# A change to a kernel

A Trainium2 kernel in raw Bass. Each change is traced through the code before it is run; then its result is given, and at the end why.

## The inputs

From the reference program:

~~~python
kernel_name = 'mk_decoder_preln_d1_seqx_r8_4970b2'
~~~

The reference program's inputs, by name, type and shape:

~~~text
x: float32 [4, 256, 256]
ctx_1024: float32 [4, 256, 128]
L0_attn_Wq: float32 [2048, 256]
L0_attn_Wk: float32 [512, 256]
L0_attn_Wv: float32 [512, 256]
L0_attn_Wo: float32 [256, 2048]
L0_xattn_in_proj_w: float32 [256, 128]
L0_xattn_conv_w: float32 [256, 4]
L0_xattn_conv_b: float32 [256]
L0_xattn_x_proj_w: float32 [40, 256]
L0_xattn_dt_proj_w: float32 [256, 8]
L0_xattn_dt_proj_b: float32 [256]
L0_xattn_A_log: float32 [256, 16]
L0_xattn_D: float32 [256]
L0_ffn_wq_gate: int32 [704, 256]
L0_ffn_s_gate: float32 [704]
L0_ffn_wq_up: int32 [704, 256]
L0_ffn_s_up: float32 [704]
L0_ffn_wq_down: int32 [256, 704]
L0_ffn_s_down: float32 [256]
~~~

## The kernel

This version passes the check below. Parts that the changes do not touch are left out, as marked.

~~~python
from contextlib import ExitStack
import numpy as np
import concourse.bass as bass
from concourse import mybir
F32 = mybir.dt.float32
BF16 = mybir.dt.bfloat16
F16 = mybir.dt.float16
I32 = mybir.dt.int32
ALU = mybir.AluOpType
ACT = mybir.ActivationFunctionType
AX = mybir.AxisListType
P = 128
B, S, HID = 4, 256, 256
H, KVH, HD = 32, 8, 64
GRP = H // KVH
TB = S // P
KT = HID // P
UNITS = B * KVH
# ... lines 19 to 21 left out
GROUPS = UNITS // KG
NS = 16
DM = 128
DI = 256
EB = DI // P
DC = 4
DR = 8
XR = DR + 2 * NS
L = B * S
HF = 704
HT = -(-HF // P)
HP = [min(P, HF - P * i) for i in range(HT)]
# ... lines 34 to 45 stand in the diff
    for u in range(UNITS):
        if u % KG == 1 and u // KG + 1 < GROUPS:
            order.append(("k", u // KG + 1))
        if u % KG == 2 and u // KG + 1 < GROUPS:
            order.append(("v", u // KG + 1))
        if u + 3 < UNITS:
            order.append(("q", u + 3))
    return order
FILLS = fill_order()
FILL_AT = {f: i for i, f in enumerate(FILLS)}
ROPES = [f for f in FILLS if f[0] != "v"]
# ... lines 57 to 65 stand in the diff
    with ctx:
        def sb(name, shape, dt=F32):
            return ctx.enter_context(nc.sbuf_tensor(name, shape, dt))
        def sem(name):
            return ctx.enter_context(nc.semaphore(name))
        LAST = B - 1
# ... lines 72 to 75 left out
        wgu_i = sb("wgu_i", [P, KT, HF], I32)
        wgu = sb("wgu", [P, 2, KT, HF], F16)
        wdn_i = sb("wdn_i", [P, HT, HID], I32)
        wdn = wdn_i[:].bitcast(F32)
        sgu = sb("sgu", [P, 2, HT])
        sdn = sb("sdn", [P, HID])
        cos_s = sb("cos_s", [P, 2, S])
        sin_s = sb("sin_s", [P, 2, S])
        xs = sb("xs", [P, B * TB, HID])
        x1 = sb("x1", [P, B * TB, HID])
        xt_all = sb("xt_all", [P, KT, L])
        stats = sb("stats", [P, B * TB, 6])
        mv = sb("mv", [P, B * TB, 2])
        rstd = sb("rstd", [P, B * TB])
# ... lines 90 to 112 left out
        par = sb("par", [P, EB, NPAR])
        a_neg = sb("a_neg", [P, EB, NS])
        a_exp = sb("a_exp", [P, EB, NS])
# ... lines 116 to 118 left out
        delta = sb("delta", [P, EB, L])
        du = sb("du", [P, EB, L])
        y = sb("y", [P, EB, L])
        decay = sb("decay", [P, 2, L])
        state = sb("state", [P, 2, L])
        bc = sb("bc", [P, 2, 2, L])
        ctxs = bc[:, 0, 0, :]
        u_s = bc[:, 1, :, :]
# ... lines 127 to 129 left out
        wide_later = x1[:, LAST * TB:B * TB, :].rearrange("p t n -> p (t n)").rearrange("p (c k) -> p c k", k=HD)
# ... lines 131 to 139 left out
        hid_t = prob1[:].rearrange("p a b s -> p (a b s)")[:, 0:HT * S].rearrange(
            "p (h s) -> p h s", h=HT)
        ps_so = ctx.enter_context(nc.psum_tensor("ps_so", [P, 4, 512], F32))
        ps_s, ps_o = ps_so[:, 0:3, :], ps_so[:, 3, :]
        ps_r = ctx.enter_context(nc.psum_tensor("ps_r", [P, 2, 512], F32))
        ps_p = ctx.enter_context(nc.psum_tensor("ps_p", [P, 2, 512], F32))
        ssm_in, tab_in, ffn_in = (sem(n) for n in ("ssm_in", "tab_in", "ffn_in"))
        wo_in = [sem(f"wo_in{g}") for g in range(KVH)]
        x_in = [sem("x_in0"), sem("x_in1")]
        wq_in = [sem(f"wq_in{g}") for g in range(KVH)]
        wk_in = [sem(f"wk_in{j}") for j in range(2)]
        wv_in = sem("wv_in")
        q_sp = [sem(f"q_sp{r}") for r in range(2)]
# ... lines 153 to 158 left out
        up_in = sem("up_in")
        act_warm = sem("act_warm")
        ctx_in, par_in = sem("ctx_in"), sem("par_in")
        bc_out, bc_in0, bc_in1, out_done = (sem(n) for n in ("bc_out", "bc_in0", "bc_in1", "out_done"))
        bc_in = [bc_in0, bc_in1]
        consts = sem("consts")
        ln_stat, ln_rstd, ln_x = sem("ln_stat"), sem("ln_rstd"), sem("ln_x")
        xt_ps, xt_sb = sem("xt_ps"), sem("xt_sb")
        v_chain, p_chain = sem("v_chain"), sem("p_chain")
        inp_ps, tap_done, conv_done, u_done = sem("inp_ps"), sem("tap_done"), sem("conv_done"), sem("u_done")
        xdbl_ps, xdbl_sb, dt_ps, dt_v = sem("xdbl_ps"), sem("xdbl_sb"), sem("dt_ps"), sem("dt_v")
        sp_e, sp_w, sp_l, a_done = sem("sp_e"), sem("sp_w"), sem("sp_l"), sem("a_done")
        sp_c = sem("sp_c")
        ssm_ready = sem("ssm_ready")
# ... lines 173 to 183 left out
        exp_done = sem("exp_done")
        attn_copied = sem("attn_copied")
        rope_add = sem("rope_add")
# ... lines 187 to 192 stand in the diff
        x1_done = sem("x1_done")
        st1_done = sem("st1_done")
# ... lines 195 to 201 left out
        wq_done = sem("wq_done")
# ... lines 203 to 240 left out
        def _(sp):
            sp.dma_start(xs[:, 0:TB, :], x[0:S, :].rearrange("(t p) n -> p t n", p=P)).then_inc(x_in[0], 16)
            with nc.allow_non_contiguous_dma(reason="weights by the halves of a head, once"):
# ... lines 244 to 254 left out
                sp.dma_start(xproj[:], xproj_t.rearrange("(e p) n -> p e n", p=P)).then_inc(ssm_in, 16)
                sp.dma_start(dtproj[:], dtproj_t).then_inc(ssm_in, 16)
            def double_k(j):
                sp.wait_ge(k_sp[j % 2], k_sp_due(j))
                sp.wait_ge(k_pool[j % 2], 16 * k_moves * (j // 2 + 1))
                i = 0 if j else 1
                sp.dma_start(kt[HD:P, j % 2, i:, :], kt[0:HD, j % 2, i:, :]).then_inc(k_in[j % 2], 16)
# ... lines 262 to 271 left out
            move_q(sp, 1, range(GRP // 2), q_sp)
            with nc.allow_non_contiguous_dma(reason="weights by the halves of a head, once"):
                load_wk(1)
            for u in range(UNITS):
                if u + 2 < UNITS:
                    move_q(sp, u + 2, range(GRP // 2), q_sp)
                if u % KG == 2 and u // KG + 1 < GROUPS:
                    double_k(u // KG + 1)
                if u < 3:
                    load_wq(sp, 5 + u)
                if u == 1:
                    sp.wait_ge(xdbl_sb, 2)
                    sp.dma_start(bc_scratch, xdbl[DR:XR, :]).then_inc(bc_out, 16)
# ... lines 285 to 297 stand in the diff
                sp.wait_ge(res_done, b + 1)
                sp.dma_start(out[b, :, :].rearrange("(t p) n -> p t n", p=P),
                             x1[:, b * TB:(b + 1) * TB, :]).then_inc(out_done, 16)
            sp.wait_ge(out_done, 16 * B)
        @block.gpsimd
        def _(pool):
# ... lines 304 to 315 left out
            def ln_rstds(lo, hi, step):
                r = rstd[:, lo * TB:hi * TB]
                pool.wait_ge(ln_stat, hi * TB)
                nc.gpsimd.tensor_scalar(r, mv[:, lo * TB:hi * TB, 1], EPS, 1.0, ALU.add, ALU.mult).then_inc(p_chain, 1)
                pool.wait_ge(p_chain, step)
                nc.gpsimd.tensor_tensor(r, r, half[:, lo * TB:hi * TB], ALU.pow).then_inc(ln_rstd, 1)
            ln_rstds(0, 1, 1)
            def add_rope(f):
# ... lines 324 to 334 stand in the diff
            move_q(nc.gpsimd, 0, range(GRP // 2, GRP), q_pool)
# ... lines 336 to 342 stand in the diff
                nc.gpsimd.tensor_scalar(r, mv1[:, lo * TB:hi * TB, 1], EPS, 1.0, ALU.add, ALU.mult
                                        ).then_inc(p_chain, 1)
# ... lines 345 to 361 stand in the diff
                nc.gpsimd.tensor_tensor(rstd2[:], mv2[:, :, 1], eps[:], ALU.add).then_inc(p_chain, 1)
                pool.wait_ge(p_chain, b + (4 if b < 2 else 5))
# ... lines 364 to 366 left out
            x1_rstd(LAST, B, 6)
# ... lines 368 to 370 left out
        def _(act):
# ... lines 372 to 378 left out
            def exps(u, part):
                act.wait_ge(nmax_done, u * 3 + 3 - part)
                r = u % 2
                for k in range(GRP if part == 0 else 2):
# ... lines 383 to 389 left out
                    nc.scalar.activation(o, i, ACT.Exp, bias=nmax[:, r, c:c + 1],
                                         accum_out=rsum[:, r, GRP + head:GRP + head + 1]).then_inc(exp_done, 1)
            def copy_pt(u, fill):
                act.wait_ge(pt_done, u * 3 + fill + 1)
                nc.scalar.activation(pt[:, fill, :], ps_r[:, fill % 2, :], ACT.Copy).then_inc(pt_copied, 1)
            def widen(u):
# ... lines 396 to 398 left out
                nc.scalar.activation(rwide(u), rinv[:, u % 2, :].rearrange("p (c k) -> p c k", k=1).to_broadcast(
                    [P, 2 * GRP, HD]), ACT.Copy).then_inc(wide_done, 1)
            def copy_rep(u):
                act.wait_ge(rep_done, u + 1)
# ... lines 403 to 416 stand in the diff
                if 1 <= u <= 4:
                    for g in (2 * u - 2, 2 * u - 1):
                        nc.scalar.dma_start(wo[:, 2 * g:2 * g + 2, :], wo_t[2 * g * P:(2 * g + 2) * P, :].rearrange(
                            "(k p) n -> p k n", p=P)).then_inc(wo_in[g], 16)
                elif u in (5, 6):
                    nc.scalar.dma_start(wgu_i[:, u - 5, :], wgate_t[(u - 5) * P:(u - 4) * P, :]).then_inc(ffn_in, 16)
                elif u == 7:
                    nc.scalar.dma_start(wdn_i[:, 0:HT - 1, :], wdown_t[0:full, :].rearrange("(k p) n -> p k n", p=P)
                                        ).then_inc(ffn_in, 16)
                elif u == 8:
                    nc.scalar.dma_start(wdn_i[0:HP[-1], HT - 1, :], wdown_t[full:HF, :]).then_inc(ffn_in, 16)
                    nc.scalar.dma_start(sdn[:], s_down.rearrange("(a n) -> a n", a=1).to_broadcast([P, HID])
                                        ).then_inc(ffn_in, 16)
                elif u in (9, 10):
                    i, v = (0, s_gate) if u == 9 else (1, s_up)
                    with nc.allow_non_contiguous_dma(reason="704 scales, once"):
                        nc.scalar.dma_start(sgu[:, i, 0:HT - 1], v[0:full].rearrange("(k p) -> p k", p=P)
                                            ).then_inc(ffn_in, 16)
                        nc.scalar.dma_start(sgu[0:HP[-1], i, HT - 1:HT], v[full:HF].rearrange("(p k) -> p k", k=1)
                                            ).then_inc(ffn_in, 16)
                elif u in (13, 14):
                    act.wait_ge(wq_done, 1)
                    nc.scalar.dma_start(wgu_i[:, u - 13, :], wup_t[(u - 13) * P:(u - 12) * P, :]).then_inc(up_in, 16)
            nc.scalar.dma_start(inproj[:], inproj_t).then_inc(ctx_in, 16)
            nc.scalar.dma_start(ctxs, ctx_t).then_inc(ctx_in, 16)
            nc.scalar.dma_start(cos_raw, cos_t[:, 0:P].rearrange("(t p) n -> p t n", p=P)).then_inc(tab_in, 16)
            with nc.allow_non_contiguous_dma(reason="the sines of the upper halves, once"):
                pick = sin_t[:, 0:2 * P].rearrange("(t p) (h two i) -> t two p h i", p=P, two=2, i=HALF)
                for t in range(TB):
                    nc.scalar.dma_start(sin_raw[:, t, :].rearrange("p (h i) -> p h i", i=HALF), pick[t, 1]
                                        ).then_inc(tab_in, 16)
            nc.scalar.dma_start(par[:], ssm_par.rearrange("(e p) n -> p e n", p=P)).then_inc(par_in, 16)
            nc.scalar.dma_start(xs[:, TB:B * TB, :], x[S:L, :].rearrange("(t p) n -> p t n", p=P)).then_inc(x_in[1], 16)
# ... lines 450 to 457 left out
            def copy_xt(b):
                act.wait_ge(xt_ps, b + 1)
                src = ps_r[:, 0, :] if b == 0 else ps_p[:, 1, :]
                nc.scalar.activation(xt_all[:, :, b * S:(b + 1) * S], src.rearrange("p (k s) -> p k s", k=KT), ACT.Copy
                                     ).then_inc(xt_sb, 1)
            def silu_u(e):
                act.wait_ge(conv_done, (DC - 1) * (e + 1))
                nc.scalar.activation(u_s[:, e, :], du[:, e, :], ACT.Silu).then_inc(u_done, 1)
# ... lines 466 to 468 left out
            for c in range(2):
                nc.scalar.activation(cos_s[:, c, :], ps_p[:, 1, 0:S], ACT.Copy).then_inc(tab_sb, 1)
                nc.scalar.activation(sin_s[:, c, :], ps_p[:, 1, S:2 * S], ACT.Copy, scale=2.0 * c - 1.0
# ... lines 472 to 477 left out
            for part in (2, 1, 0):
                exps(0, part)
            for i in range(2):
                act.wait_ge(xdbl_ps, i + 1)
                nc.scalar.activation(xdbl[:, i * 512:(i + 1) * 512], ps_p[0:XR, i, :], ACT.Copy
# ... lines 483 to 522 stand in the diff
                    silu_z(0)
            def silu_z(b):
                if b:
                    act.wait_ge(gz_done, b)
                for t in range(TB):
                    i = b * TB + t
                    nc.scalar.activation(sz[:, t, :], x1[:, i, :], ACT.Silu, bias=nmr1[:, i:i + 1],
                                         scale=rstd1[:, i:i + 1]).then_inc(sz_done, 1)
            def copy_x2t(b):
                act.wait_ge(x2t_ps, b + 1)
                nc.scalar.activation(xh2_t[:, 0, :, :], ps_r[:, 1, :].rearrange("p (k s) -> p k s", k=KT),
                                     ACT.Copy).then_inc(x2t_sb, 1)
            def gates(b):
                for i in range(HT):
                    act.wait_ge(gu_ps, b * HT + i + 1)
                    if b or i >= 2:
                        act.wait_ge(hid_done, b * HT + i - 1)
                    m = HP[i]
                    nc.scalar.activation(gate[0:m, i % 2, :], ps_s[0:m, i % 3, 0:S], ACT.Silu,
                                         scale=sgu[0:m, 0, i:i + 1]).then_inc(gate_done, 1)
            def ffn(b):
                if b + 2 < B:
                    if b + 2 == LAST:
# ... lines 546 to 548 left out
                if b < LAST:
                    copy_x2t(b + 1)
            for u in range(UNITS):
                unit(u)
            silu_z(1)
            copy_x2t(0)
            act.wait_ge(ffn_in, 16 * 9)
            for b in range(B):
                ffn(b)
        @block.vector
        def _(dve):
            chain = [0]
            def then(ins):
                chain[0] += 1
                ins.then_inc(v_chain, 1)
                dve.wait_ge(v_chain, chain[0])
            dve.sem_inc(x1_done, 1)
            def ln_stats(lo, hi):
                for i in range(lo * TB, hi * TB):
                    nc.vector.bn_stats(stats[:, i, :], xs[:, i, :]).then_inc(v_chain, 1)
                chain[0] += (hi - lo) * TB
                dve.wait_ge(v_chain, chain[0])
                for i in range(lo * TB, hi * TB):
                    nc.vector.bn_aggr(mv[:, i, :], stats[:, i, :]).then_inc(ln_stat, 1)
            def ln_apply(lo, hi, step):
                dve.wait_ge(ln_rstd, step)
                dve.wait_ge(ln_stat, hi * TB)
                for i in range(lo * TB, hi * TB):
                    nc.vector.tensor_scalar(x1[:, i, :], xs[:, i, :], mv[:, i, 0:1], rstd[:, i:i + 1],
                                            ALU.subtract, ALU.mult).then_inc(ln_x, 1)
            dve.wait_ge(x_in[0], 16)
            ln_stats(0, 1)
            ln_apply(0, 1, 1)
            def rope(f):
# ... lines 583 to 597 left out
                if f[0] == "q":
                    nc.vector.tensor_tensor(rc[:, r % 2, :, :], ps, cos_s[:], ALU.mult).then_inc(rope_mul, 1)
                    nc.vector.tensor_tensor(rs[:], ps[:, ::-1, :], sin_s[:], ALU.mult).then_inc(rope_mul, 1)
# ... lines 601 to 605 left out
            def negmax(u):
                for part in (2, 1, 0):
                    dve.wait_ge(score_done, u * 3 + 3 - part)
# ... lines 609 to 617 left out
            def convolve(e, lags):
# ... lines 619 to 622 left out
                for lag in lags:
                    if lag > 1:
                        dve.wait_ge(conv_done, (DC - 1) * e + lag - 1)
                    nc.vector.scalar_tensor_tensor(acc[:, :, lag:], src[:, :, 0:S - lag],
                                                   par[:, e, DC - 1 - lag:DC - lag], acc[:, :, lag:],
                                                   ALU.mult, ALU.add).then_inc(conv_done, 1)
            def add_dt(i):
                e, h = divmod(i, 2)
                dve.wait_ge(dt_ps, i + 1)
                nc.vector.tensor_scalar(delta[:, e, h * 512:(h + 1) * 512], ps_p[:, 1, :],
                                        par[:, e, DC + 1:DC + 2], None, ALU.add).then_inc(dt_v, 1)
# ... lines 634 to 637 left out
            rope(("q", 0))
            convolve(0, range(2, DC))
# ... lines 640 to 690 stand in the diff
                dve.wait_ge(rep_copied, u + 1)
                if b:
                    dve.wait_ge(wo_done, u - KVH + 1)
                nc.vector.tensor_tensor(attn_t[:, 2 * g:2 * g + 2, :], ps_o[:].rearrange("p (k s) -> p k s", k=2),
                                        rep_s[:, u % 2, :].rearrange("p (k s) -> p k s", k=2), ALU.mult
                                        ).then_inc(attn_copied, 1)
            def add_attention(b):
# ... lines 698 to 716 stand in the diff
                    nc.vector.bn_stats(stats[:, i, :], x1[:, i, :]).then_inc(v_chain, 1)
                chain[0] += (hi - lo) * TB
                dve.wait_ge(v_chain, chain[0])
                for i in range(lo * TB, hi * TB):
                    nc.vector.bn_aggr(mv1[:, i, :], stats[:, i, :]).then_inc(st1_done, 1)
            def x1_nmr(lo, hi, step):
                dve.wait_ge(r1_done, step)
                nc.vector.scalar_tensor_tensor(nmr1[:, lo * TB:hi * TB], mv1[:, lo * TB:hi * TB, 0], -1.0,
# ... lines 725 to 774 stand in the diff
                nc.vector.tensor_tensor(gz, y[:, :, b * S:(b + 1) * S], sz, ALU.mult).then_inc(gz_done, 1)
            def sum_x2(b):
                dve.wait_ge(gt_ps, b + 1)
                nc.vector.tensor_tensor(xs[:, b * TB:(b + 1) * TB, :],
                                        ps_r[:, 0, :].rearrange("p (t n) -> p t n", t=TB),
                                        x1[:, b * TB:(b + 1) * TB, :], ALU.add).then_inc(x2_done, 1)
                dve.wait_ge(x1_done, 2)
                dve.wait_ge(x2_done, b + 1)
                for t in range(TB):
                    nc.vector.bn_stats(stats[:, t, :], xs[:, b * TB + t, :]).then_inc(bn2_done, 1)
# ... lines 785 to 788 left out
            def norm_x2(b):
                dve.wait_ge(r2_done, b + 1)
                dve.wait_ge(st2_done, b * TB + TB)
                for t in range(TB):
                    nc.vector.tensor_scalar(xh2[:, t, :], xs[:, b * TB + t, :], mv2[:, t, 0:1],
                                            rstd2[:, t:t + 1], ALU.subtract, ALU.mult).then_inc(xh2_done, 1)
            def split_x2(b):
                dve.wait_ge(x2t_sb, b + 1)
                nc.vector.tensor_tensor(xh2_t[:, 1, :, :], ps_r[:, 1, :].rearrange("p (k s) -> p k s", k=KT),
                                        xh2_t[:, 0, :, :], ALU.subtract).then_inc(x2lo_done, 1)
            def hidden(b, i):
                m = HP[i]
                dve.wait_ge(gate_done, b * HT + i + 1)
                if i == 0 and b:
                    dve.wait_ge(dn_ps, b * TB)
                nc.vector.scalar_tensor_tensor(hid_t[0:m, i, :], ps_s[0:m, i % 3, S:2 * S],
                                               sgu[0:m, 1, i:i + 1], gate[0:m, i % 2, :],
                                               ALU.mult, ALU.mult).then_inc(hid_done, 1)
            def result(b):
                dve.wait_ge(dn_ps, b * TB + TB)
                nc.vector.tensor_tensor(x1[:, b * TB:(b + 1) * TB, :], ps_p[:, :, 0:HID],
                                        xs[:, b * TB:(b + 1) * TB, :], ALU.add).then_inc(res_done, 1)
            def ffn(b):
                for i in range(HT):
# ... lines 813 to 815 left out
                    if i == 2 and b == 0:
                        x1_stats(LAST, B)
                    if i == 3 and b + 2 < B:
                        gate_z(b + 2)
                if b < LAST:
# ... lines 821 to 823 left out
                if b == 0:
                    x1_nmr(LAST, B, 3)
                result(b)
# ... lines 827 to 834 stand in the diff
            scale_attn(UNITS - 1)
            gate_z(1)
            split_x2(0)
            sum_x2(1)
            add_attention(LAST)
# ... lines 840 to 842 left out
        def _(pe):
            pe.wait_ge(consts, 8)
            def transpose_x(b):
                o = ps_r[:, 0, :] if b == 0 else ps_p[:, 1, :]
                pe.wait_ge(ln_x, TB * (b + 1))
                if b == 1:
                    pe.wait_ge(dt_v, 2 * EB)
                elif b:
                    pe.wait_ge(xt_sb, b)
                for k in range(KT):
                    for t in range(TB):
                        last = nc.tensor.transpose(o[:, k * S + t * P:k * S + (t + 1) * P],
                                                   x1[:, b * TB + t, k * P:(k + 1) * P], ident[:])
                last.then_inc(xt_ps, 1)
# ... lines 857 to 861 left out
            def project_dt(i):
                e, h = divmod(i, 2)
                pe.wait_ge(xdbl_sb, 2)
                if i:
                    pe.wait_ge(dt_v, i)
                nc.tensor.matmul(ps_p[:, 1, :], dtproj[:, e * P:(e + 1) * P], xdbl[0:DR, h * 512:(h + 1) * 512],
                                 start=True, stop=True).then_inc(dt_ps, 1)
            def fill(f):
                kind, i = f
                at, bank = FILL_AT[f], fill_bank(f)
# ... lines 872 to 899 left out
            def scores(u):
# ... lines 901 to 908 left out
                def dot(bank, col, h, t, keys, start=False):
                    lo = (h % 2) * HD
# ... lines 911 to 920 left out
                if u == 0:
                    pe.wait_ge(conv_done, EB * (DC - 1))
# ... lines 923 to 1004 left out
            pe.wait_ge(tab_in, 16 * (1 + TB))
# ... lines 1006 to 1015 left out
            pe.wait_ge(ssm_in, 32)
            pe.wait_ge(u_done, EB)
            pe.wait_ge(rope_mul, 6)
            pe.wait_ge(v_copied, 1)
            for h in range(2):
                for e in range(EB):
                    last = nc.tensor.matmul(ps_p[0:XR, h, :], xproj[:, e, :], u_s[:, e, h * 512:(h + 1) * 512],
                                            start=(e == 0), stop=(e == EB - 1))
                last.then_inc(xdbl_ps, 1)
            fill(("q", 2))
            def unit(u):
                transpose_p(u, 0)
# ... lines 1028 to 1035 stand in the diff
                    project_dt(1)
                if u % KG == 1 and u // KG + 1 < GROUPS:
                    fill(("k", u // KG + 1))
                if u % KG == 2 and u // KG + 1 < GROUPS:
# ... lines 1040 to 1051 stand in the diff
                pe.wait_ge(gz_done, b + 1)
                if b == 0:
                    pe.wait_ge(pt_copied, 3 * UNITS)
                else:
                    pe.wait_ge(x2_done, b)
                for lt in range(TB):
                    for et in range(EB):
# ... lines 1059 to 1061 left out
            def transpose_x2(b):
# ... lines 1063 to 1065 left out
                else:
                    pe.wait_ge(rep_copied, UNITS)
# ... lines 1068 to 1072 left out
            def gate_up(b, tiles):
                pe.wait_ge(x2lo_done, b + 1)
                for i in tiles:
                    m = HP[i]
                    if b or i >= 3:
                        pe.wait_ge(hid_done, b * HT + i - 2)
# ... lines 1079 to 1086 left out
            def down(b):
# ... lines 1088 to 1091 left out
                for t in range(TB):
                    tiles = range(HT) if t == 0 else (HT - 1, *range(HT - 1))
                    for n, i in enumerate(tiles):
                        m = HP[i]
                        if t == 0:
                            pe.wait_ge(hid_done, b * HT + i + 1)
# ... lines 1098 to 1108 left out
            for u in range(UNITS - 1):
                unit(u)
            transpose_p(UNITS - 1, 0)
            transpose_p(UNITS - 1, 1)
            out_project((LAST, 6))
            transpose_p(UNITS - 1, 2)
            replicate(UNITS - 1)
            transpose_gz(0)
            values(UNITS - 1)
# ... lines 1118 to 1124 stand in the diff
           L0_xattn_conv_b, L0_xattn_x_proj_w, L0_xattn_dt_proj_w, L0_xattn_dt_proj_b, L0_xattn_A_log,
           L0_xattn_D, L0_ffn_wq_gate, L0_ffn_s_gate, L0_ffn_wq_up, L0_ffn_s_up, L0_ffn_wq_down,
           L0_ffn_s_down):
# ... lines 1128 to 1132 left out
    scale = np.repeat(np.array([HD ** -0.5] * GRP + [1.0], np.float32), HD)
    cos_t = (np.tile(cos, (1, 2 * (GRP + 1))) * scale).astype(np.float32)
    sin_t = (np.tile(np.concatenate([-sin, sin], 1), (1, GRP + 1)) * scale).astype(np.float32)
# ... lines 1136 to 1165 left out
~~~

## The check

Each version is built for the chip and then run in the instruction-level simulator with its race detector on. The run must end, and the outputs must be finite and agree with the reference within bounds. A version can fail by a data race, a semaphore race, a deadlock, NaN or inf, wrong values, a read of memory that it has not written, or a refusal by the build. The simulator fills memory that was never written with NaN and refuses most reads of bytes that still belong to an earlier tile.

## Change 1, to the kernel above

~~~diff
--- before.py
+++ after.py
@@ -34,12 +34,14 @@
 EPS = 1e-5
 ZERO_POINT = 128.0
 MASKED = -3.0e38
-TWICE = (10, 14, 18, 22, 25, 26)
-SCANS = [0 if u < 5 or u == UNITS - 1 else 2 if u in TWICE else 1 for u in range(UNITS)]
+FIRST_SCAN = 3
+HALVES = [0 if u < FIRST_SCAN or u == UNITS - 1 else 3 if u in (4, 6, 10, 14, 18, 22, 26, 28) else 2
+          for u in range(UNITS)]
 WO_LAG = 4
 WO_PAIRS = {8 * b + g + WO_LAG: ((b, g),) for b in range(B - 1) for g in range(KVH)}
 WO_PAIRS.update({UNITS - 4 + i: ((B - 1, 2 * i), (B - 1, 2 * i + 1)) for i in range(3)})
-DOWN_AT = (12, 16, 19, 20, 23, 24)
+DOWN_AT = {9: (0,), 13: (1,), 21: (2,), 29: (3,), 30: (4, 5)}
+X1_STATS_AT = {17: 0, 25: 1, 29: 2}
 NPAR = DC + 3 + NS
 def fill_order():
     order = [("k", 0), ("q", 0), ("q", 1), ("v", 0), ("q", 2)]
@@ -57,9 +59,37 @@
 ROPE_AT = {f: i for i, f in enumerate(ROPES)}
 def fill_bank(f):
     return FILL_AT[f] % 2 if FILL_AT[f] < 4 else 0
-def scans(u):
-    at = sum(SCANS[:u])
-    return range(at, at + SCANS[u])
+def plan_scans():
+    v = 2 * NS
+    order = [(i, h) for i in range(v - 2) for h in range(2)] + [(i, h) for h in range(2) for i in (v - 2, v - 1)]
+    plan, at = [], 0
+    for n in HALVES:
+        steps = []
+        for i, h in order[at:at + n]:
+            if h and steps and steps[-1] == (i, 0, 1):
+                steps[-1] = (i, 0, 2)
+            else:
+                steps.append((i, h, h + 1))
+        plan.append(steps)
+        at += n
+    return plan
+SCANS = plan_scans()
+STEPS = [s for steps in SCANS for s in steps]
+STEP_AT = {(v, h): i for i, (v, lo, hi) in enumerate(STEPS) for h in range(lo, hi)}
+def lead_scans(u):
+    return SCANS[u] if HALVES[u] < 3 else SCANS[u][:1]
+def more_scans(u):
+    return SCANS[u][len(lead_scans(u)):]
+def sums_after(u):
+    done = []
+    for v, lo, hi in SCANS[u]:
+        if v >= 2 * NS - 2:
+            done.append((v, lo, hi))
+        elif hi == 2:
+            done.append((v, 0, 2))
+    return done
+def sums_before(v, lo):
+    return v // 2 + (lo if v >= 2 * NS - 2 else 0)
 def decoder_layer(nc, x, ctx_t, wqkv_t, wo_t, cos_t, sin_t, inproj_t, ssm_par, xproj_t, dtproj_t,
                   wgate_t, wup_t, wdown_t, s_gate, s_up, s_down, bc_scratch, out):
     ctx = ExitStack()
@@ -187,6 +217,8 @@
         wide_done, rep_done, rep_copied = sem("wide_done"), sem("rep_done"), sem("rep_copied")
         decay_done = sem("decay_done")
         decay_free = sem("decay_free")
+        scan_done = sem("scan_done")
+        down_done = sem("down_done")
         drive_done = sem("drive_done")
         hc_done = sem("hc_done")
         y_sum = [sem(f"y_sum{e}") for e in range(EB)]
@@ -285,13 +317,13 @@
                 if u == 2:
                     sp.wait_ge(bc_out, 16)
                     load_bc(0)
-                for v in scans(u - 1) if u else ():
+                for v, lo, hi in sums_after(u - 1) if u else ():
                     if v % 2 == 1 and v // 2 + 2 < NS:
-                        sp.wait_ge(hc_done, v + 1)
+                        sp.wait_ge(hc_done, STEP_AT[v, 1] + 1)
                         load_bc(v // 2 + 2)
                 if u % KG == 1 and u // KG + 1 < GROUPS:
                     move_k(sp, u // KG + 1, range(KG // 2), k_sp)
-                if u == 4:
+                if u == 3:
                     sp.wait_ge(ssm_ready, 5)
                     load_bc(1)
             for b in range(B):
@@ -324,11 +356,18 @@
                 r = ROPE_AT[f]
                 pool.wait_ge(rope_mul, 2 * (r + 1))
                 nc.gpsimd.tensor_tensor(rc[:, r % 2, :, :], rc[:, r % 2, :, :], rs[:], ALU.add).then_inc(rope_add, 1)
-            def add_y(v):
-                pool.wait_ge(hc_done, v + 1)
-                if v >= 2:
-                    pool.wait_ge(y_sum[v % 2], 16 * (v // 2))
-                nc.gpsimd.dma_start(y[:, v % 2, :], state[:, v % 2, :], accum_op=ALU.add).then_inc(y_sum[v % 2], 16)
+            def add_y(v, lo, hi):
+                pool.wait_ge(hc_done, STEP_AT[v, hi - 1] + 1)
+                if sums_before(v, lo):
+                    pool.wait_ge(y_sum[v % 2], 16 * sums_before(v, lo))
+                cols = slice(lo * L // 2, hi * L // 2)
+                nc.gpsimd.dma_start(y[:, v % 2, cols], state[:, v % 2, cols], accum_op=ALU.add
+                                    ).then_inc(y_sum[v % 2], 16)
+            def ln_apply(b):
+                pool.wait_ge(ln_rstd, 2)
+                for i in range(b * TB, (b + 1) * TB):
+                    nc.gpsimd.tensor_scalar(x1[:, i, :], xs[:, i, :], mv[:, i, 0:1], rstd[:, i:i + 1],
+                                            ALU.subtract, ALU.mult).then_inc(ln_x, 1)
             add_rope(("k", 0))
             move_first_k(nc.gpsimd, 1)
             add_rope(("q", 0))
@@ -336,7 +375,6 @@
             move_k(nc.gpsimd, 0, range(KG // 2, KG), k_pool)
             add_rope(("q", 1))
             move_q(nc.gpsimd, 1, range(GRP // 2, GRP), q_pool)
-            ln_rstds(1, B, 2)
             def x1_rstd(lo, hi, step):
                 r = rstd1[:, lo * TB:hi * TB]
                 pool.wait_ge(st1_done, hi * TB)
@@ -345,17 +383,24 @@
                 pool.wait_ge(p_chain, step)
                 nc.gpsimd.tensor_tensor(r, r, half[:, lo * TB:hi * TB], ALU.pow).then_inc(r1_done, 1)
             for u in range(UNITS):
-                for v in scans(u - 1)[:1] if u else ():
-                    add_y(v)
+                for v, lo, hi in sums_after(u - 1)[:1] if u else ():
+                    add_y(v, lo, hi)
                 if u + 2 < UNITS:
                     add_rope(("q", u + 2))
                     move_q(nc.gpsimd, u + 2, range(GRP // 2, GRP), q_pool)
-                for v in scans(u - 1)[1:] if u else ():
-                    add_y(v)
+                for v, lo, hi in sums_after(u - 1)[1:] if u else ():
+                    add_y(v, lo, hi)
+                if u == 0:
+                    ln_rstds(1, B, 2)
+                if u == 1:
+                    ln_apply(1)
+                    ln_apply(2)
+                if u == 2:
+                    ln_apply(3)
                 if u % KG == 1 and u // KG + 1 < GROUPS:
                     add_rope(("k", u // KG + 1))
                     move_k(nc.gpsimd, u // KG + 1, range(KG // 2, KG), k_pool)
-                if u == UNITS - 3:
+                if u == UNITS - 2:
                     x1_rstd(0, LAST, 3)
             def ffn_rstd(b):
                 pool.wait_ge(st2_done, b * TB + TB)
@@ -403,14 +448,17 @@
                 if u >= 2:
                     act.wait_ge(attn_copied, u - 1)
                 nc.scalar.activation(rep_s[:, u % 2, :], ps_r[:, 1, :], ACT.Copy).then_inc(rep_copied, 1)
-            def decays(v):
+            def decays(v, lo, hi):
                 if v == 0:
                     act.wait_ge(ssm_ready, 5)
-                    act.wait_ge(bc_out, 16)
-                act.wait_ge(decay_free, v + 1)
+                if v < 2:
+                    act.wait_ge(decay_free, v + 1)
+                else:
+                    act.wait_ge(scan_done, STEP_AT[v - 2, hi - 1] + 1)
+                part = slice(lo * B // 2, hi * B // 2)
                 nc.scalar.activation(
-                    decay[:, v % 2, :].rearrange("p (b s) -> p b s", b=B)[:, :, 1:],
-                    delta[:, v % 2, :].rearrange("p (b s) -> p b s", b=B)[:, :, 1:],
+                    decay[:, v % 2, :].rearrange("p (b s) -> p b s", b=B)[:, part, 1:],
+                    delta[:, v % 2, :].rearrange("p (b s) -> p b s", b=B)[:, part, 1:],
                     ACT.Exp, scale=a_neg[:, v % 2, v // 2:v // 2 + 1]).then_inc(decay_done, 1)
             full = P * (HT - 1)
             def load_weights(u):
@@ -483,40 +531,57 @@
                                      ).then_inc(xdbl_sb, 1)
             widen(0)
             nc.scalar.activation(a_exp[:], par[:, :, DC + 3:], ACT.Exp).then_inc(a_done, 1)
-            def prepare_scan(u):
-                if u < EB:
-                    e = u
-                    act.wait_ge(dt_v, 2 * (e + 1))
-                    nc.scalar.activation(decay[:, e, :], delta[:, e, :], ACT.Abs).then_inc(sp_e, 1)
-                    act.wait_ge(sp_e, 2 * e + 1)
-                    nc.scalar.activation(decay[:, e, :], decay[:, e, :], ACT.Exp, scale=-1.0).then_inc(sp_e, 1)
-                if u == EB:
-                    for e in range(EB):
-                        act.wait_ge(sp_w, e + 1)
-                        nc.scalar.activation(y[:, e, :], state[:, e, :], ACT.Ln).then_inc(sp_l, 1)
+            def exp_delta(e):
+                act.wait_ge(dt_v, 2 * (e + 1))
+                nc.scalar.activation(decay[:, e, :], delta[:, e, :], ACT.Abs).then_inc(sp_e, 1)
+                act.wait_ge(sp_e, 2 * e + 1)
+                nc.scalar.activation(decay[:, e, :], decay[:, e, :], ACT.Exp, scale=-1.0).then_inc(sp_e, 1)
+            def one_plus(e):
+                act.wait_ge(sp_e, 2 * e + 2)
+                nc.scalar.activation(state[:, e, :], decay[:, e, :], ACT.Copy, bias=1.0).then_inc(sp_w, 1)
+            def logs(e):
+                act.wait_ge(sp_w, e + 1)
+                nc.scalar.activation(y[:, e, :], state[:, e, :], ACT.Ln).then_inc(sp_l, 1)
+            def dequantise(i):
+                act.wait_ge(up_in if i else ffn_in, 16 * (2 if i else 9))
+                nc.scalar.activation(wgu[:, i, :, :], wgu_i[:], ACT.Copy, bias=-ZERO_POINT).then_inc(wq_done, 1)
             def unit(u):
                 nxt = u + 1 < UNITS
                 copy_pt(u, 0)
                 copy_pt(u, 1)
-                for v in scans(u)[:1]:
-                    decays(v)
+                for v, lo, hi in lead_scans(u):
+                    decays(v, lo, hi)
+                if u == 1:
+                    exp_delta(1)
                 if nxt:
                     exps(u + 1, 2)
                 copy_pt(u, 2)
                 copy_rep(u)
+                if u == 3:
+                    copy_xt(2)
                 if nxt:
                     exps(u + 1, 1)
                     exps(u + 1, 0)
                 if u % KG == 2 and u // KG + 1 < GROUPS:
                     copy_v(u // KG + 1)
+                if u == 0:
+                    exp_delta(0)
                 if nxt:
                     widen(u + 1)
-                for v in scans(u)[1:]:
-                    decays(v)
-                if 1 <= u < B:
-                    copy_xt(u)
-                if u <= EB:
-                    prepare_scan(u)
+                for v, lo, hi in more_scans(u):
+                    decays(v, lo, hi)
+                if u == 0:
+                    one_plus(0)
+                if u == 1:
+                    one_plus(1)
+                    logs(0)
+                    logs(1)
+                if u == 2:
+                    copy_xt(1)
+                if u == 3:
+                    copy_xt(3)
+                if u in (11, 15):
+                    dequantise((11, 15).index(u))
                 load_weights(u)
                 if u == UNITS - 2:
                     act.wait_ge(r1_done, 2)
@@ -640,51 +705,46 @@
             convolve(1, range(1, DC))
             rope(("q", 1))
             negmax(0)
-            dve.wait_ge(x_in[1], 16)
-            ln_stats(1, B)
-            ln_apply(1, B, 2)
             reciprocals(0)
-            def prepare_scan(g):
-                if g == 1:
-                    dve.wait_ge(a_done, 1)
-                    nc.vector.tensor_scalar(a_neg[:], a_exp[:], -1.0, None, ALU.mult).then_inc(ssm_ready, 1)
-                if g in (1, 2):
-                    e = g - 1
-                    dve.wait_ge(sp_e, 2 * (e + 1))
-                    nc.vector.tensor_scalar(state[:, e, :], decay[:, e, :], 1.0, None, ALU.add).then_inc(sp_w, 1)
-                    dve.wait_ge(sp_w, e + 1)
-                    nc.vector.scalar_tensor_tensor(decay[:, e, :], state[:, e, :], 1.0, decay[:, e, :],
-                                                   ALU.subtract, ALU.subtract).then_inc(sp_c, 1)
-                if g >= 3:
-                    e = g - 3
-                    dve.wait_ge(sp_c, e + 1)
-                    dve.wait_ge(sp_l, e + 1)
-                    then(nc.vector.tensor_tensor(y[:, e, :], y[:, e, :], decay[:, e, :], ALU.subtract))
-                    then(nc.vector.scalar_tensor_tensor(delta[:, e, :], delta[:, e, :], 0.0, y[:, e, :],
-                                                        ALU.max, ALU.add))
-                    dve.wait_ge(u_done, e + 1)
-                    nc.vector.tensor_tensor(du[:, e, :], delta[:, e, :], u_s[:, e, :], ALU.mult
-                                            ).then_inc(ssm_ready, 1)
-                    nc.vector.tensor_scalar(y[:, e, :], u_s[:, e, :], par[:, e, DC + 2:DC + 3], None, ALU.mult
-                                            ).then_inc(ssm_ready, 1)
-                    nc.vector.memset(decay[:, e, :].rearrange("p (b s) -> p b s", b=B)[:, :, 0:1], 0.0
-                                     ).then_inc(decay_free, 1)
-            def drive(v):
-                n = v // 2
+            def soften(e):
+                dve.wait_ge(sp_w, e + 1)
+                dve.wait_ge(sp_e, 2 * (e + 1))
+                then(nc.vector.scalar_tensor_tensor(decay[:, e, :], state[:, e, :], 1.0, decay[:, e, :],
+                                                    ALU.subtract, ALU.subtract))
+                then(nc.vector.scalar_tensor_tensor(delta[:, e, :], delta[:, e, :], 0.0, decay[:, e, :],
+                                                    ALU.max, ALU.subtract))
+            def finish_delta(e):
+                dve.wait_ge(sp_l, e + 1)
+                then(nc.vector.tensor_tensor(delta[:, e, :], delta[:, e, :], y[:, e, :], ALU.add))
+                dve.wait_ge(u_done, e + 1)
+                nc.vector.tensor_tensor(du[:, e, :], delta[:, e, :], u_s[:, e, :], ALU.mult
+                                        ).then_inc(ssm_ready, 1)
+                nc.vector.tensor_scalar(y[:, e, :], u_s[:, e, :], par[:, e, DC + 2:DC + 3], None, ALU.mult
+                                        ).then_inc(ssm_ready, 1)
+                nc.vector.memset(decay[:, e, :].rearrange("p (b s) -> p b s", b=B)[:, :, 0:1], 0.0
+                                 ).then_inc(decay_free, 1)
+            def columns(lo, hi):
+                return slice(lo * L // 2, hi * L // 2)
+            def drive(v, lo, hi):
+                n, cols = v // 2, columns(lo, hi)
+                if v == 0:
+                    dve.wait_ge(ssm_ready, 5)
                 dve.wait_ge(bc_in[n % 2], (n // 2 + 1) * 32)
                 if v >= 2:
                     dve.wait_ge(y_sum[v % 2], 16 * (v // 2))
-                nc.vector.tensor_tensor(state[:, v % 2, :], du[:, v % 2, :], bc[:, n % 2, 0, :], ALU.mult
+                nc.vector.tensor_tensor(state[:, v % 2, cols], du[:, v % 2, cols], bc[:, n % 2, 0, cols], ALU.mult
                                         ).then_inc(drive_done, 1)
-            def scan(v):
-                dve.wait_ge(drive_done, v + 1)
-                dve.wait_ge(decay_done, v + 1)
-                nc.vector.tensor_tensor_scan(state[:, v % 2, :], decay[:, v % 2, :], state[:, v % 2, :], 0.0,
-                                             ALU.mult, ALU.add).then_inc(decay_free, 1)
-            def times_c(v):
-                dve.wait_ge(decay_free, v + 3)
-                nc.vector.tensor_tensor(state[:, v % 2, :], state[:, v % 2, :], bc[:, (v // 2) % 2, 1, :], ALU.mult
-                                        ).then_inc(hc_done, 1)
+            def scan(v, lo, hi):
+                cols = columns(lo, hi)
+                dve.wait_ge(drive_done, STEP_AT[v, lo] + 1)
+                dve.wait_ge(decay_done, STEP_AT[v, lo] + 1)
+                nc.vector.tensor_tensor_scan(state[:, v % 2, cols], decay[:, v % 2, cols], state[:, v % 2, cols], 0.0,
+                                             ALU.mult, ALU.add).then_inc(scan_done, 1)
+            def times_c(v, lo, hi):
+                cols = columns(lo, hi)
+                dve.wait_ge(scan_done, STEP_AT[v, lo] + 1)
+                nc.vector.tensor_tensor(state[:, v % 2, cols], state[:, v % 2, cols], bc[:, (v // 2) % 2, 1, cols],
+                                        ALU.mult).then_inc(hc_done, 1)
             def scale_attn(u):
                 b, g = divmod(u, KVH)
                 dve.wait_ge(pv_done, u + 1)
@@ -698,19 +758,11 @@
                 dve.wait_ge(wo_done, KVH * (b + 1))
                 nc.vector.tensor_tensor(x1[:, b * TB:(b + 1) * TB, :], ps_p[:, 1, :].rearrange("p (t n) -> p t n", t=TB),
                                         xs[:, b * TB:(b + 1) * TB, :], ALU.add).then_inc(x1_done, 1)
-            def dequantise_gate():
-                dve.wait_ge(ffn_in, 16 * 9)
-                nc.vector.tensor_scalar(wgu[:, 0, :, :], wgu_i[:], ZERO_POINT, None, ALU.subtract
-                                        ).then_inc(wq_done, 1)
-            def dequantise_up():
-                dve.wait_ge(up_in, 32)
-                nc.vector.tensor_scalar(wgu[:, 1, :, :], wgu_i[:], ZERO_POINT, None, ALU.subtract
-                                        ).then_inc(wq_done, 1)
             def dequantise_down(i):
                 m = HP[i]
                 dve.wait_ge(ffn_in, 16 * 9)
                 nc.vector.scalar_tensor_tensor(wdn[0:m, i, :], wdn_i[0:m, i, :], ZERO_POINT,
-                                               sdn[0:m, :], ALU.subtract, ALU.mult).then_inc(wq_done, 1)
+                                               sdn[0:m, :], ALU.subtract, ALU.mult).then_inc(down_done, 1)
             def x1_stats(lo, hi):
                 dve.wait_ge(x1_done, 1 + hi)
                 for i in range(lo * TB, hi * TB):
@@ -725,50 +777,54 @@
                                                rstd1[:, lo * TB:hi * TB], ALU.mult, ALU.mult
                                                ).then_inc(r1_done, 1)
             def unit(u):
-                todo = scans(u)
                 if u >= KVH + WO_LAG and u % KVH == WO_LAG:
                     add_attention(u // KVH - 1)
                 if u + 2 < UNITS:
                     rope(("q", u + 2))
                 if u == 0:
                     add_dt(0)
-                if u == 1:
-                    add_dt(3)
                 if u:
                     scale_attn(u - 1)
                 if u + 1 < UNITS:
                     negmax(u + 1)
                 if u == 0:
                     add_dt(1)
+                    dve.wait_ge(x_in[1], 16)
+                    ln_stats(1, B)
                     add_dt(2)
-                if 1 <= u < 5:
-                    prepare_scan(u)
-                for v in todo[:1]:
-                    drive(v)
-                    scan(v)
+                if u == 1:
+                    dve.wait_ge(a_done, 1)
+                    nc.vector.tensor_scalar(a_neg[:], a_exp[:], -1.0, None, ALU.mult).then_inc(ssm_ready, 1)
+                if u in (1, 2):
+                    soften(u - 1)
+                for v, lo, hi in lead_scans(u):
+                    drive(v, lo, hi)
+                for v, lo, hi in lead_scans(u):
+                    scan(v, lo, hi)
                 if u % KG == 1 and u // KG + 1 < GROUPS:
                     rope(("k", u // KG + 1))
                 if u + 1 < UNITS:
                     reciprocals(u + 1)
-                for v in todo[:1]:
-                    times_c(v)
-                for v in todo[1:]:
-                    drive(v)
-                    scan(v)
-                    times_c(v)
-                if u == 11:
-                    dequantise_gate()
-                if u == 15:
-                    dequantise_up()
-                if u in DOWN_AT:
-                    dequantise_down(DOWN_AT.index(u))
-                if u == UNITS - 5:
-                    x1_stats(0, LAST - 1)
-                if u == UNITS - 4:
-                    x1_stats(LAST - 1, LAST)
+                if u == 0:
+                    add_dt(3)
+                if u == 2:
+                    finish_delta(0)
+                    finish_delta(1)
+                for v, lo, hi in lead_scans(u):
+                    times_c(v, lo, hi)
+                for v, lo, hi in more_scans(u):
+                    drive(v, lo, hi)
+                    scan(v, lo, hi)
+                    times_c(v, lo, hi)
+                for i in DOWN_AT.get(u, ()):
+                    dequantise_down(i)
+                if u in X1_STATS_AT:
+                    x1_stats(X1_STATS_AT[u], X1_STATS_AT[u] + 1)
                 if u == UNITS - 2:
                     x1_nmr(0, LAST, 1)
             def gate_z(b):
+                for e in range(EB):
+                    dve.wait_ge(y_sum[e], 16 * (NS if b < B // 2 else NS + 1))
                 dve.wait_ge(sz_done, b * TB + TB)
                 if b:
                     dve.wait_ge(gt_ps, b)
@@ -827,8 +883,6 @@
             for u in range(UNITS - 1):
                 unit(u)
             scale_attn(UNITS - 2)
-            for e in range(EB):
-                dve.wait_ge(y_sum[e], 16 * NS)
             gate_z(0)
             sum_x2(0)
             norm_x2(0)
@@ -1028,8 +1082,6 @@
                 transpose_p(u, 1)
                 if u == 0:
                     project_dt(0)
-                if u == 1:
-                    project_dt(3)
                 if u + 1 < UNITS:
                     scores(u + 1)
                 if u == 0:
@@ -1040,12 +1092,16 @@
                     fill(("v", u // KG + 1))
                 transpose_p(u, 2)
                 replicate(u)
-                if 1 <= u < B:
-                    transpose_x(u)
+                if u == 0:
+                    project_dt(2)
+                if u in (2, 3):
+                    transpose_x(u - 1)
                 out_project(*WO_PAIRS.get(u, ()))
                 values(u)
                 if u == 0:
-                    project_dt(2)
+                    project_dt(3)
+                if u == 3:
+                    transpose_x(3)
                 if u + 3 < UNITS:
                     fill(("q", u + 3))
             def transpose_gz(b):
@@ -1118,7 +1174,8 @@
             transpose_x2(0)
             transpose_gz(1)
             out_project((LAST, KVH - 1))
-            pe.wait_ge(wq_done, 2 + HT)
+            pe.wait_ge(wq_done, 2)
+            pe.wait_ge(down_done, HT)
             for b in range(B):
                 ffn(b)
 def kernel(x, ctx_1024, L0_attn_Wq, L0_attn_Wk, L0_attn_Wv, L0_attn_Wo, L0_xattn_in_proj_w, L0_xattn_conv_w,
~~~

### Trace

1. Hunks in order.
 - Constants: `SCANS` per whole channel becomes `HALVES` counts of half-scans; `DOWN_AT` becomes a dict; `X1_STATS_AT` is new.
 - `plan_scans`, `STEP_AT`, `lead_scans`, `more_scans`, `sums_after`, `sums_before`.
 - New semaphores `scan_done`, `down_done`.
 - SP: `load_bc` waits on `hc_done` by step; `load_bc(1)` moves to u == 3.
 - Pool: `add_y` by columns; `ln_apply` for batches 1..3 moves to Pool; `x1_rstd(0, LAST, 3)` moves to u == UNITS-2.
 - Act: `decays` by parts, waiting on `scan_done`; softplus pieces `exp_delta`, `one_plus`, `logs`; `dequantise` of gate/up; `copy_xt` moved.
 - DVE: `soften`, `finish_delta`, half `drive`/`scan`/`times_c`, `gate_z` waits.
 - PE: `project_dt` and `transpose_x` moved; final waits split.

2. Plan count. v = 32, so `order` has 30*2+4 = 64 halves. `HALVES` is 0 for u = 0,1,2 and 31, leaving 28 units (3..30). Eight carry 3 and twenty carry 2: 24+40 = 64. All halves are planned. L = 1024, a half is 512 columns, two batches. A half starts at a batch boundary, where decay is 0 by the memset, so scan initial 0.0 is right.

3. Plan by hand. u=3 (2): (0,0,2). u=4 (3): (1,0,2),(2,0,1). u=5 (2): (2,1,2),(3,0,1). u=6 (3): (3,1,2),(4,0,2). u=10: after u=6, 10 halves are used, so u=7..9 are (5),(6),(7); u=10 gives (8,0,2),(9,0,1). u=11..13 each give second half then first half; u=14 closes. Pairs 4/6, 10/14, 18/22, 26/28 restore parity. Total through u=28: 28 minus two units of 2 = 60, so u=29 takes (30,0),(31,0) and u=30 takes (30,1),(31,1). In the tail, `order` for h=0 gives (30,0,1),(31,0,1); a step merges only with (i,0,1) at the end of the list and h=1, and new units start empty. No false merge.

4. Lead and more. With 3 halves, `lead_scans` has one step. u=6: lead (3,1,2), more (4,0,2). With 2 halves unaligned, lead has two steps, e.g. (2,1,2),(3,0,1). DVE drives both, then scans both, then later times_c both, so step order in `drive_done`, `scan_done`, `hc_done` equals `STEPS`. Act emits `lead_scans` then `more_scans`, the same order; `decay_done` counts agree.

5. Can Act's `decays` deadlock on `scan_done`? Step (v) waits for v-2's step with index hi-1. For u=5 lead (2,1,2) waits for `STEP_AT[0,1]`=0 → 1; (3,0,1) waits for `STEP_AT[1,0]`=1 → 2. Both are scanned in u=3,4. u=29: (30,0,1) needs (28,0): u=28 has three halves after 57 at start, so (28,1),(29,0,2); hence v 28 half 0 was u=27. u=30: (30,1) waits (28,1), earlier. Waits are on earlier units. For u=4 more (2,0,1): waits `STEP_AT[0,0]`, u=3. Fine.
 For a half decay reuse, v-2's scan of that half has read it. When v-2 was whole and v is half, step index is the whole. When v is whole and v-2 was split, `STEP_AT[v-2,1]` is the later. Closed by increasing indices.

6. `drive` overwrites state half. Earlier accumulate DMA for v-2 must have finished: wait `y_sum[v%2] >= 16*(v//2)`. `sums_after` issues one sum per v below 30 after its last half, so v//2 sums cover 0..v-2. For v=30: 15 sums each. v=31 (1,2) waits 16*15 too: the state half 1 was released by v=29's sum; the concurrent half-0 sum of 31 touches other columns. But may y_sum reach 240 with a later DMA's partial increments? The half-0 DMA is issued after Pool waits `sums_before`=15, so no mix. For (30,1): `sums_before` = 15+1 = 16, waits 256. Ordered. Total per parity is 17 = NS+1, matching `gate_z`.
 Drive for v at half 0, with v-2's sum outstanding: in u=5, (3,0,1) needs the sum of v=1, issued by Pool at its iteration u=5 via `sums_after(4)`. `sums_after(4)`: (1,0,2); (2,0,1) not finished. Pool issues it as [:1], needing hc_done 2, made by DVE in u=4. In u=5 DVE waits in `drive` after rope and negmax; Pool's add_y comes first in its iteration 5, after iteration 4. No cycle. u=6: (3,1,2) waits v=1's sum; (4,0,2) waits v=2's sum, issued at Pool u=6 in `sums_after(5)`: step (2,1,2) hi==2, so appended. Closed.
 u=30: (30,1),(31,1) need 240: v=28 and 29 sums at Pool u=29. Closed.

7. `gate_z(0)` waits 16*NS = 256 for half 0: columns 0..511 are batches 0 and 1. `b < B//2` fits. The Pool issue of half-1 sums requires 256 first, so 256 exactly means half 0 landed, yet a second DMA may have started; `wait_ge(256)` after more increments is still ordered by Pool's wait. But the check may ask whether increments from different DMAs can meet the wait; they are serialised. `sums_after(30)` is issued at Pool u=31: `[:1]` and `[1:]`. hc_done of the last steps comes from DVE u=30. Closed. `add_rope` guarded by u+2.
 gate_z(2) is called in ffn(0), gate_z(1) before add_attention(LAST). fine.

8. `bc` reloads. `load_bc(n+2)` overwrites `bc[:, n%2]` and waits `hc_done >= STEP_AT[v,1]+1` for odd v. Both v=2n and 2n+1 have all steps at or before that index for v<30 (v//2+2<16 means v≤27). Loop over `sums_after(u-1)` hits v odd exactly once for v<30. `STEP_AT[v,1]` is the final step. Drive waits `(n//2+1)*32` on `bc_in`. `load_bc(1)` at u=3 waits `ssm_ready` 5, since `bc[:,1]` aliases `u_s`: readers are du and y products. ssm_ready = 1 + 2*2 = 5. Is SP at u=3 stuck? The DVE signals in u=2's `finish_delta`. Before it SP did u=2's move_q for u+2 = 4. DVE u=2 depends on q 4? rope(("q",4)) on DVE needs PE fill q4 in PE unit 1. Closed. xproj matmuls read `u_s`, before xdbl and hence dt_v; ordered transitively.
 `load_bc(0)` overwrites `ctxs = bc[:,0,0,:]` at u=2 after `bc_out`; unchanged.

9. dt order. PE: unit 0 does project_dt 0,1,2,3; each waits `dt_v >= i`; DVE does add_dt(0) and add_dt(1), add_dt(2) in u=0, then add_dt(3) after reciprocals(1). PE `project_dt(1)` stands between scores(1) and transpose_p(0,2); project 2 after replicate(0); project 3 after values(0). Does DVE's add_dt(2) block something PE needs? PE reaching project_dt(2) needs transpose_p(0,2) and replicate(0): they need Act copies and DVE `reciprocals(0)`, issued before unit 0. `replicate(0)` uses Act `widen(0)`, already issued before. Act u=0: copy_pt(0,0/1), exps(1,2) needs negmax(1), which precedes add_dt(1); copy_pt 2; copy_rep. Closed. scores(1) done before project_dt(1); negmax(1) satisfied.
 `add_dt(3)` waits project_dt(3) after values(0), which needs pt copied and v. Reciprocals(1) comes before: it needs Act exps(1,*), which follow copy_rep(0), then widen(1) after. Act `exp_delta(0)` waits dt_v 2. Closed. add_dt(3) before DVE u=1 scale_attn(0): PE values(0) may wait on attn_copied only for an earlier unit. Closed.

10. `ps_p[:,1,:]` use. transpose_x(1) at PE u=2 waits `dt_v >= 4`, then writes ps_p bank 1; copy_xt(1) by Act at end of u=2. PE u=3 transpose_x(2) waits xt_sb 2, copy_xt(2) is after copy_rep(3) on Act. Then transpose_x(3) after values(3), waits `xt_sb` 3. copy_xt(3) is at Act end of u=3. PE at u=3's transpose_x(3) waits copy_xt(2), which needs replicate(3), before transpose_x(2) on PE. Act's copy_xt(2) waits xt_ps 3. Closed; exps(4) follow and need negmax(4), from scores(4) earlier in PE unit 3. Who else uses ps_p bank 1? out_project starts at WO_LAG 4: u=4. Its first write after copy_xt(3): the wait on xt_sb for out_project is in left-out lines 857–1004; previously transpose_x(3) also preceded at u=3. `fill_bank` is 0 for later fills. Formerly order at u=3 was transpose_x(3) then values; the same guard `xt_sb` 4 suffices if present, unseen.

11. `x1` rows as source: Pool `ln_apply` writes x1[:, b*TB..]. LAST rows alias `wide_later`, used by `rwide(u)` for some u. Previously ln_apply(1,B) on DVE wrote the LAST rows before unit 0, and transpose_x(3) read them at u=3. Hence rwide must use `wide_later` only after u≥4 or so; widen's guards are lines 396–398, left out. Now transpose_x(3) is after values(3), and Act issues widen(4) in u=3 before copy_xt(3). The question is whether widen(4) writes `wide_later` while PE has not transposed it. Formerly, too, widen(4) preceded Act's copy_xt(3), while PE transposed before values(3), not ordered against widen(4) by program order alone. So an explicit guard or a threshold above 4 is implied; its exact semaphore is unseen. If widen waits xt_ps 4 at u+1=4, PE's transpose_x(3) waits only xt_sb 3 and ln_x, which Act already supplied by copy_xt(2). No deadlock.

12. Pool `ln_apply` reads mv from DVE ln_stats(1,B): `ln_rstds` waits ln_stat 8, so mv is done; ln_rstd 2 orders rstd. ln_rstds step 2 on p_chain is now after unit 0 ropes; p_chain order 1,2,3 holds: x1_rstd step 3, then ffn_rstd 4,5, x1_rstd(LAST) 6. ln_x counts: DVE 2, then Pool 3..8. Two engines increment `ln_x`, but transpose_x(0) waits 2 and its result precedes; DVE's are ordered before through p_chain? Pool waits ln_stat, incremented by DVE after its ln_apply issue; the wait 2 can it be met by Pool's? DVE's ln_apply of batch 0 completes before PE's transpose_x(0), feeding the fills, then rope and scores, then Pool's rope wait. Ordered. The x1 tensor_scalar with two pointer scalars, fp32 in SBUF, on Pool is legal; Pool already uses tensor_scalar.

13. Softplus. Act `exp_delta(0)` writes decay[:,0] with |delta|, then exp(-). It waits dt_v 2. `one_plus(e)` waits sp_e 2e+2, which is this instruction; order of exp_delta(1) at u=1 before one_plus(1). sp_e is 4 then. state is first written here; buffers are dedicated by name. logs waits sp_w. logs reads state; y written. DVE soften: decay = (state-1)-decay, delta = max(delta,0)-decay; finish: delta += y. That equals max + log(w) - ((w-1)-e), matching the old. Act one_plus reads decay before soften's write: sp_w wait. exp_delta reads delta before soften: sp_e wait. soften(0) at DVE u=1, soften(1) at u=2; drive at u=3 overwrites state, logs ended by sp_l. DVE `soften(0)` waits sp_w 1: Act u=0's end. `sp_w` of e=1: u=1's end. Act one_plus with Copy and bias=1.0 immediate is the same form the file uses elsewhere with scale. `finish_delta(0)` waits sp_l 1, at Act u=1 end; closed.
 The memset of decay column 0 follows soften through `then`. `decays(0)` waits ssm_ready 5 and decay_free 1; for v=1 decay_free 2.

14. bc_out wait removed from decays(0): did it guard `xdbl` or `decay`? Decay has no visible alias; the DMA reads `xdbl`. drive(0) writes state after bc_in, which follows bc_out on SP. If lines 116–118 alias something to decay, such as xdbl, exp_delta already wrote it earlier in unit 0, in old code as well before that wait; part of xdbl could not lie there while project_dt read it.

15. `dequantise` on Act: (wgu_i - 128) to F16, an I32 input; exact. Gate waits ffn_in 16*9: increments are u=5,6 (2), 7 (1), 8 (2), 9,10 (4) = 9, all issued before u=11. `load_weights(13)` waits wq_done 1; only Act now increments wq_done. dequantise(1) at u=15 waits up_in 32 from u=13,14. PE waits wq_done 2 and down_done 6. DOWN_AT: 0..5 at 9,13,21,29,30,30 → 6; the DVE at u=9 waits ffn_in 144, which Act issues at u=9 and u=10.
 Does this block? DVE u=9's dequantise_down(0) waits for Act's u=10 load_weights. Act u=10 must pass copy_pt(10,·), lead decays (8,0,2), exps(11,·), widen(11), and more decays. exps(11,2) needs negmax(11), issued by DVE in unit 10, after unit 9's dequantise_down. Act's load_weights(10) stands after exps(11) in Act unit 10. DVE unit 9 → ffn_in 144 → Act unit 10 end → exps(11) → `nmax_done` u*3+3-part for u=11 → DVE unit 10 negmax(11). A cycle.
 Recount of ffn_in: u=5 one, u=6 one, u=7 one, u=8 two, u=9 two, u=10 two: nine, as the passing constant `16 * 9`. Before u=10 only seven = 112. No other printed increment exists; wgu_i's are these. Old first DOWN_AT was 12, beyond u=10. Could left-out lines issue load_weights early? Printed `load_weights(u)` is called in Act unit(u). Lines 262–271 and 315 are not shown, but the total 9 equals the printed ones, and a semaphore already above would break the guard.

16. Does Act reach load_weights(10) by another route? `for part` exps in `exps(u, part)` begin with `act.wait_ge(nmax_done, ...)`: u=11, part 2 needs 34. `negmax` per part increments nmax_done; by unit 9 DVE has issued negmax(10), giving 33. So 34 is not met. The stop is certain.

17. Remaining. X1_STATS_AT: x1_stats(0,1) at u=17 waits x1_done 2, from add_attention(0) at u=12; (1) at 25 after 20; (2) at 29 after 28. x1_rstd at Pool UNITS-2 waits st1_done 6; x1_nmr at DVE u=30 waits r1_done 1. No second fault.

18. Forecast: the half-scan counts, `y_sum` and the softplus rearrangement hold on the printed lines. The first failure is certain on every schedule: DVE in unit 9 waits in `dequantise_down(0)` for `ffn_in` 144, Act cannot issue the last two loads until DVE's unit 10 supplies negmax(11), so a deadlock follows.

Verdict before the run: it deadlocks (chance of passing: 4 in 100).

### Result

The version deadlocked.

~~~text
DeadlockException: Deadlock detected!
simulate(): machine quiescent with 12 timeline(s) still parked — deadlock:
  Core 0: ACT waits for DVE, DVE waits for ACT.
  Core 0: ACT is stuck at I-1240 (Activation, kernel.py:435): nmax_done (Sem176) is 33 and must be >= 34. DVE I-2305 (TensorReduce, kernel.py:675) would add 1, but comes 7 instructions after I-2293, where DVE is stuck; 62 more instructions would add to it.
  Core 0: DVE is stuck at I-2293 (TensorScalarPtr, kernel.py:764): ffn_in (Sem102) is 112 and must be >= 144. ACT I-1263 (DMACopy, kernel.py:481) would add 16, but comes 16 instructions after I-1240, where ACT is stuck; 1 more instruction would add to it.
  Core 0: PE is stuck at I-3952 (EventSemaphore, just before kernel.py:952): rope_mul (Sem174) is 32 and must be >= 34. DVE I-2298 (TensorTensor, kernel.py:664) would add 1, but comes 3 instructions after I-2293, where DVE is stuck; 47 more instructions would add to it.
  Core 0: PL is stuck at I-597 (TensorTensor, kernel.py:358): rope_mul (Sem174) 
~~~

## Trying a fix

Step 15 found this fault and step 16 closed the escape. DVE stands at `ffn_in` 112 of 144, in the `dequantise_down(0)` that `DOWN_AT` puts in unit 9; ACT stands at `nmax_done` 33 of 34, before its unit 10 loads. The repair moves that call behind `negmax(11)`.

~~~diff
--- before.py
+++ after.py
@@ -41,5 +41,5 @@
 WO_PAIRS = {8 * b + g + WO_LAG: ((b, g),) for b in range(B - 1) for g in range(KVH)}
 WO_PAIRS.update({UNITS - 4 + i: ((B - 1, 2 * i), (B - 1, 2 * i + 1)) for i in range(3)})
-DOWN_AT = {9: (0,), 13: (1,), 21: (2,), 29: (3,), 30: (4, 5)}
+DOWN_AT = {11: (0,), 13: (1,), 21: (2,), 29: (3,), 30: (4, 5)}
 X1_STATS_AT = {17: 0, 25: 1, 29: 2}
 NPAR = DC + 3 + NS
~~~

At unit 11 DVE has already issued `negmax(11)` and `reciprocals(11)`, so ACT can finish unit 10 and bring `ffn_in` to 144. The later entries stand behind it, and `down_done` still reaches `HT` = 6. No buffer or semaphore is added. The remaining risk is a fault hidden behind unit 9, likeliest in the tail, where `gate_z(0)` now waits only for half of the last sums and the place of `gz` is left out. Chance of passing: 77 in 100.

The patched version passed the check.

The pass confirms that the cycle is gone and that the run hid no second fault; the doubt about `gate_z(0)` and `gz`, which leans on a left-out line, did not come true. The patched version was not run on a chip. The patch cures the fault and gives up a little of the change: the first down tile is dequantised two units later. Unit 10 would also do by the printed order, since `negmax(u + 1)` precedes `dequantise_down(i)` there.

## Why change 1 failed

The rule comes from the code and the message: a wait must not need an increment that its own engine's later work enables. Before the change DVE first waited for `ffn_in` 144 at `u == 11`, in `dequantise_gate()`, and `DOWN_AT` started at 12. Both stand behind `negmax(11)`, which Act needs before it issues the last counted load in unit 10, and that order protected the wait.

A chip would hang too: the Trainium skill's page on hangs names unsatisfiable semaphore waits as a cause (not run).

The trace in hindsight. Steps 15 and 16 decided it, and both hold. One detail is false in step 3: "28 minus two units of 2 = 60" is not a valid sum. The right count is 64 halves less two each for u = 29 and 30, which leaves 60 through u = 28.

Step 9 is also loose where it says that `exps(1,*)` follow `copy_rep(0)`, and so is step 10 where `exps(4)` follow `copy_xt(2)`: in Act's unit `exps(u + 1, 2)` stands before `copy_rep(u)`, and only parts 1 and 0 come after. No conclusion changes.

Steps 10 and 11 rested on unseen guards for `ps_p` and `wide_later`, and step 14 on unseen aliases. The deadlock alone does not settle them; the patched version, which keeps those orders, shows that the check accepts them.

To carry over. When a consumer of one load is moved earlier but waits on a semaphore shared by several loads, find where the last counted load is issued and whether its issuer first needs later work of the waiting engine.
